# A change to a kernel

A Trainium2 kernel in raw Bass. Each change is traced through the code before it is run; then its result is given, and at the end why.

## The inputs

From the reference program:

~~~python
kernel_name = 'mk_xattn_ffn_d2_seqx_r8_9ae9b9'
~~~

The reference program's inputs, by name, type and shape:

~~~text
x: float32 [8, 128, 128]
ctx_1024: float32 [8, 128, 128]
mask_1x1xSxS2_bk1: bool [1, 1, 128, 128]
L0_xattn_Wq: float32 [128, 128]
L0_xattn_bq: float32 [128]
L0_xattn_Wk: float32 [128, 128]
L0_xattn_bk: float32 [128]
L0_xattn_Wv: float32 [128, 128]
L0_xattn_bv: float32 [128]
L0_xattn_Wo: float32 [128, 128]
L0_xattn_bo: float32 [128]
L0_xattn_rpe_table: float32 [32, 16]
L0_ffn_U1: float32 [128, 32]
L0_ffn_V1: float32 [32, 512]
L0_ffn_b1: float32 [512]
L0_ffn_U2: float32 [512, 32]
L0_ffn_V2: float32 [32, 128]
L0_ffn_b2: float32 [128]
L1_xattn_Wq: float32 [16, 128, 8]
L1_xattn_bq: float32 [16, 8]
L1_xattn_Wk: float32 [16, 128, 8]
L1_xattn_bk: float32 [16, 8]
L1_xattn_Wv: float32 [16, 128, 8]
L1_xattn_bv: float32 [16, 8]
L1_xattn_Wo: float32 [128, 128]
L1_xattn_bo: float32 [128]
L1_ffn_gate_w: float32 [16, 128]
L1_ffn_w_gate: float32 [16, 128, 64]
L1_ffn_w_up: float32 [16, 128, 64]
L1_ffn_w_down: float32 [16, 64, 128]
L1_ffn_sw_gate: float32 [128, 64]
L1_ffn_sw_up: float32 [128, 64]
L1_ffn_sw_down: float32 [64, 128]
~~~

## The kernel

This version passes the check below. Parts that the changes do not touch are left out, as marked.

~~~python
from contextlib import ExitStack
import numpy as np
import concourse.bass as bass
from concourse import mybir
F32 = mybir.dt.float32
BF16 = mybir.dt.bfloat16
U8 = mybir.dt.uint8
ACT = mybir.ActivationFunctionType
ALU = mybir.AluOpType
AX = mybir.AxisListType
BATCH, SEQ, D = 8, 128, 128
HEADS, DK = 16, 8
HALF = HEADS // 2
PAIRS = BATCH // 2
TOK = 2 * SEQ
FF, RANK = 512, 32
FCH = FF // 128
EXPERTS, HID, TOPK = 16, 64, 8
ECH = EXPERTS * HID // 128
BUCKETS, MAX_DISTANCE = 32, 512
REL = 2 * SEQ - 1
MASKED = float(2 ** 100)
# ... lines 23 to 25 left out
Q_PART = (0, 0, 0, 1, 1, 2)
K_PART = (0, 1, 2, 0, 1, 0)
PRODS = len(Q_PART)
HROWS = PRODS * DK
SROWS = 2 * HROWS
QROWS = SROWS + 3
VW = 32
def bass_xattn_ffn_moe(nc, x_d, ctx_d, mask_d, wqk_d, wv_d, wo_d, bqk_d, bv_d, rows_d, table_d, u1t_d, v1_d, b1_d,
                       u2t_d, v2_d, gate_d, wg_d, wu_d, wd_d, swd_d, ident_d, onehot_d, expsel_d, out_d):
    rel_d = nc.dram_tensor("rel_bias_scratch", (HEADS, REL + 1), F32, kind="Internal").ap()
    with ExitStack() as ctx:
# ... lines 37 to 39 left out
        def sem(name):
            if name not in sems:
                sems[name] = ctx.enter_context(nc.semaphore(name))
            return sems[name]
        def after(eng, name, p, n=None, of=1):
            n = of if n is None else n
            v = p * of + n
            if not (isinstance(v, int) and v <= 0):
                eng.wait_ge(sem(name), v)
        def before(eng, name, p, of=1):
            if not (isinstance(p, int) and p == 0):
                eng.wait_ge(sem(name), p * of)
        bank = [ctx.enter_context(nc.psum_tensor(f"bank{i}", [128, 512], F32)) for i in range(8)]
        Y_BANK = bank[7]
        FRONT = ["xcT", "k0", "k1", "q0", "v0", "v1"]
        LATE = (["xn3T", "logit", "combT", "shared", "C10", "C11", "nmT10", "nmT11", "o1"]
# ... lines 56 to 68 stand in the diff
            if isinstance(turn, str):
                return [u for u in BODY[ring] if u in LATE]
            skip = LATE if isinstance(turn, int) and turn == 0 else FRONT if isinstance(turn, int) and turn == PAIRS - 1 else []
            return [u for u in BODY[ring] if u not in skip]
        def number(ring, name, turn):
# ... lines 74 to 76 left out
            if isinstance(turn, str) and turn == "setup":
                return n % k, n // k
            if isinstance(turn, int) and turn == 0:
                n += len(SETUP[ring])
                return n % k, n // k
            n += len(SETUP[ring]) + len(uses(ring, 0))
# ... lines 83 to 86 left out
        def fill(pe, ring, name, turn):
            k, n = number(ring, name, turn)
            if not (isinstance(n, int) and n == 0):
                pe.wait_ge(sem(f"{ring}_free{k}"), n)
            return BANKS[ring][k]
        def filled(ins, ring, name, turn):
            ins.then_inc(sem(f"{ring}_full{number(ring, name, turn)[0]}"), 1)
        def read(eng, ring, name, turn):
            k, n = number(ring, name, turn)
            eng.wait_ge(sem(f"{ring}_full{k}"), n + 1)
            return BANKS[ring][k]
        def free(ins, ring, name, turn):
            ins.then_inc(sem(f"{ring}_free{number(ring, name, turn)[0]}"), 1)
        def freed(eng, ring, name, turn):
            k, n = number(ring, name, turn)
            eng.wait_ge(sem(f"{ring}_free{k}"), n + 1)
        wqk = sb("wqk", [128, 2, 2, D])
        wv = sb("wv", [128, 2, D])
        wo = sb("wo", [128, 2, D])
        bqk = sb("bqk", [128, 4])
# ... lines 107 to 111 left out
        u1t = sb("u1t", [RANK, D])
        v1 = sb("v1", [RANK, FF])
        b1 = sb("b1", [128, FCH])
        u2t = sb("u2t", [RANK, FF])
        v2 = sb("v2", [RANK, D])
        w1 = sb("w1", [128, FF])
        w2 = sb("w2", [128, FCH, D])
        gate = sb("gate", [EXPERTS, D])
        gsq = sb("gsq", [EXPERTS, D])
        gss = sb("gss", [EXPERTS, 2])
        gateT = sb("gateT", [128, EXPERTS])
# ... lines 123 to 126 left out
        ident = sb("ident", [128, 128])
        identb = sb("identb", [128, 128], BF16)
        expsel = sb("expsel", [3 * EXPERTS, ECH, 128], BF16)
        mask8 = sb("mask8", [SEQ, SEQ], U8)
        maskn = sb("maskn", [SEQ, SEQ])
        relrow = sb("relrow", [HEADS, REL + 1])
        biasq = sb("biasq", [SEQ, HALF, 2, SEQ])
        half = sb("half", [128, 4])
# ... lines 135 to 141 left out
        xcT = sb("xcT_sb", [128, 2, TOK])
# ... lines 143 to 150 left out
        kf = sb("kf", [128, 2, TOK])
        kr = sb("kr", [128, 2, TOK])
        ksp = sb("ksp", [128, 3, 2, TOK], BF16)
        qz = [sb(f"qz{l}", [QROWS, HALF, 2, TOK], BF16) for l in range(2)]
        kst = [sb(f"kst{l}", [QROWS, HALF, TOK], BF16) for l in range(2)]
# ... lines 156 to 172 left out
        expself = fw[0:3 * EXPERTS].rearrange("p a t -> p (a t)").rearrange("p (c u) -> p c u", c=ECH)
# ... lines 174 to 189 left out
        combT = sb("combT_sb", [3 * EXPERTS, TOK], BF16)
# ... lines 191 to 196 left out
        def _(sp):
            def load_pair(p):
                sp.dma_start(x0[:], x_d[bass.ds(2 * p, 2)].rearrange("b s d -> s b d")).then_inc(sem("x0_in"), 16)
                sp.dma_start(cx[:], ctx_d[bass.ds(2 * p, 2)].rearrange("b s d -> s b d")).then_inc(sem("cx_in"), 16)
            def stack_q(l, p):
                after(sp, f"q_split{l}", p)
                for n, part in enumerate(Q_PART):
                    for hh in range(2):
                        r = 2 * DK * n + DK * hh
                        sp.dma_start(qz[l][r:r + DK, :, hh, :],
                                     qsp[64 * hh:64 * hh + 64, part, l, :]).then_inc(sem(f"qz{l}_in"), 16)
            def stack_k(l, p):
                for n, part in enumerate(K_PART):
                    r = 2 * DK * n
                    sp.dma_start(kst[l][r:r + 2 * DK, :, :], ksp[:, part, l, :]).then_inc(sem(f"kst{l}_in"), 16)
            def max_rows(b, turn):
# ... lines 213 to 230 stand in the diff
            freed(sp, "m", "rel0", "setup")
            sp.dma_start(rel_d, relrow[:]).then_inc(sem("stored"), 16)
            sp.wait_ge(sem("stored"), 16)
            for hh in range(2):
# ... lines 235 to 245 stand in the diff
            after(sp, "k_split1", 0)
            sp.dma_start(wg[:], wg_d).then_inc(sem("moe_in"), 16)
            sp.dma_start(wu[:], wu_d).then_inc(sem("moe_in"), 16)
            sp.dma_start(wd[:], wd_d).then_inc(sem("moe_in"), 16)
            sp.dma_start(swd[:], swd_d).then_inc(sem("moe_in"), 16)
            def store(p, first):
                after(sp, "xout", p, of=2)
                sp.dma_start(out_d[bass.ds(first, 2)].rearrange("b s d -> s b d"), xout[:]).then_inc(sem("stored"), 16)
            def body(i):
                first = isinstance(i, int) and i == 0
                last = isinstance(i, int) and i == PAIRS - 1
                out_row = 2 * (i - 1) if isinstance(i, int) else sp.snap(2 * i - 2)
                if not last:
# ... lines 259 to 283 left out
        def _(pool):
            def power(n, p):
                after(pool, f"ve{n}", p)
                pool.tensor_tensor(rstd[:, n, :], ve[:, n, :], half[:, 0:2], ALU.pow).then_inc(sem(f"rstd{n}"), 1)
            def residual(n, src):
                pool.tensor_tensor(res[n][:], src[:], rowb[:, n], ALU.add).then_inc(sem(f"res{n}"), 1)
# ... lines 290 to 294 left out
            def split_k(l, p, turn):
# ... lines 296 to 299 left out
                pool.tensor_tensor(kr[:, l], kf[:, l], ksp[:, 0, l], ALU.subtract).then_inc(sem(f"k_rest{l}"), 1)
                after(pool, f"k_mid{l}", p)
                pool.tensor_tensor(ksp[:, 2, l], kr[:, l], ksp[:, 1, l], ALU.subtract).then_inc(sem(f"k_split{l}"), 1)
            def add_value_bias(l, p, turn):
                if l == 0:
                    freed(pool, "m", "v1", turn)
                elif not (isinstance(turn, int) and turn == 0):
                    read(pool, "m", "C11", turn)
                pool.tensor_tensor(va[:, l, :, :, 0:DK],
                                   vf[:].rearrange("p (b l h d) -> p b l h d", b=2, l=2, d=DK)[:, :, l],
                                   bvb[:].rearrange("p b (l h d) -> p b l h d", l=2, d=DK)[:, :, l],
                                   ALU.add).then_inc(sem(f"va{l}"), 1)
            def router_norm(p):
                after(pool, "ss_clamped", p)
                pool.tensor_tensor(rn[:], sc[:], half[:, 0:2], ALU.pow).then_inc(sem("rn"), 1)
# ... lines 315 to 325 stand in the diff
            pool.wait_ge(sem("va_cleared"), 1)
            add_value_bias(0, 0, "setup")
            def body(i):
                first = isinstance(i, int) and i == 0
                last = isinstance(i, int) and i == PAIRS - 1
# ... lines 331 to 341 stand in the diff
                if not last:
                    residual(0, x0)
                    split_k(1, i + 1, i)
                    add_value_bias(0, i + 1, i)
                power(2, i)
# ... lines 347 to 352 left out
            power(3, PAIRS - 1)
            router_norm(PAIRS - 1)
        @block.scalar
        def _(act):
            def copy_turned(dst, name, turn):
                src = read(act, "m", name, turn)
                free(act.activation(dst, src[:, 0:TOK], ACT.Copy), "m", name, turn)
            def copy_front(turn):
                src = read(act, "m", "xcT", turn)
                free(act.activation(xcT[:], src[:], ACT.Copy), "m", "xcT", turn)
            def project_q(l, p, turn):
                src = read(act, "m", f"q{l}", turn)[:, 0:TOK]
                before(act, f"qz{l}_in", p, of=2 * PRODS * 16)
                scale = SCALE if l else -SCALE
                act.activation(qf[:, l], src, ACT.Identity, bias=bqs[:, l:l + 1], scale=scale)
                free(act.activation(qsp[:, 0, l], src, ACT.Identity, bias=bqs[:, l:l + 1], scale=scale),
                     "m", f"q{l}", turn)
# ... lines 370 to 383 stand in the diff
                act.activation(ksp[:, 0, 1], kf[:, 1], ACT.Copy).then_inc(sem("k_top1"), 1)
            def middle_k(l, p):
                after(act, f"k_rest{l}", p)
                act.activation(ksp[:, 1, l], kr[:, l], ACT.Copy).then_inc(sem(f"k_mid{l}"), 1)
            def copy_v(p, turn):
                for b in range(2):
                    src = read(act, "m", f"v{b}", turn)
                    if b == 0:
                        before(act, "va1", p)
                    free(act.activation(vf[:, b * TOK:(b + 1) * TOK], src[:, 0:TOK], ACT.Copy), "m", f"v{b}", turn)
            def max_turned(b, turn):
                src = read(act, "m", f"nmT1{b}", turn)
                v = src[:].bitcast(BF16)[0:3 * HEADS, 0:SEQ]
                free(act.activation(nmT[:, b], v, ACT.Copy), "m", f"nmT1{b}", turn)
            def weights(b, c, i):
                after(act, f"mx0{b}", i, c + 1, 4)
                for s in range(4 * c, 4 * c + 4):
                    ins = act.activation(es[:, b, s], es[:, b, s], ACT.Exp, bias=mx[:, 0, b, s:s + 1], scale=-1.0)
                ins.then_inc(sem(f"p0{b}"), 1)
# ... lines 403 to 414 stand in the diff
                    free(act.activation(pt[:, 1, b, 4 * c:4 * c + 4, :], src[:], ACT.Exp), "t", f"T1{b}{c}", turn)
            def gelu_input(n, i):
                src = read(act, "m", f"ff{n}", i)
                for k in range(2):
                    f = 2 * n + k
                    ins = act.activation(fv[:, f], src[:, k * TOK:(k + 1) * TOK], ACT.Identity, bias=b1[:, f:f + 1])
                free(ins, "m", f"ff{n}", i)
                freed(act, "m", f"ff{n}", i)
                act.activation(fs[:, 2 * n:2 * n + 2], fv[:, 2 * n:2 * n + 2], ACT.Square, scale=GELU_A ** 0.5)\
# ... lines 424 to 428 left out
            def router_squares(p):
                after(act, "xn3", p, of=2)
                for b in range(2):
                    act.activation(sq[:, b], xn[3][:, b], ACT.Square, accum_out=ss[:, b:b + 1]).then_inc(sem("ss"), 1)
# ... lines 433 to 435 left out
            def copy_comb(turn):
                src = read(act, "m", "combT", turn)
                v = src[:].bitcast(BF16)[0:3 * EXPERTS, 0:TOK]
                free(act.activation(combT[:], v, ACT.Copy), "m", "combT", turn)
            def gate_tanh(c, p, turn):
                if c >= 4:
                    after(act, "ga", p, c - 3, ECH + 1)
                if c < ECH:
                    src, rows = read(act, "s", f"gu{c}", turn), 128
                else:
                    src, rows = read(act, "m", "shared", turn), HID
                act.activation(gth[0:rows, c % 4], src[0:rows, 0:TOK], ACT.Tanh, scale=0.5).then_inc(sem("gth"), 1)
# ... lines 448 to 487 stand in the diff
                if not last:
                    copy_v(i + 1, i)
# ... lines 490 to 502 stand in the diff
                gelu_tanh(0, i)
                gelu_tanh(1, i)
                if not first:
                    for c in range(2, 6):
                        gate_tanh(c, p, i)
                copy_turned(xnT[2][:], "xn2T", i)
                project_q(1, i, i)
                if not first:
                    gate_tanh(6, p, i)
                middle_q(1, i)
                if not first:
                    for c in range(7, ECH + 1):
                        gate_tanh(c, p, i)
# ... lines 516 to 532 left out
        def _(dve):
            def variance(n, src, p):
# ... lines 535 to 537 left out
                dve.tensor_copy(dummy[:, 1:2], half[:, 0:1]).then_inc(sem("wait_carried"), 1)
# ... lines 539 to 541 left out
                dve.tensor_scalar(ve[:, n], mv[:, n, :, 1], LN_EPS, None, ALU.add).then_inc(sem(f"ve{n}"), 1)
            def normalize(n, src, p):
                after(dve, f"rstd{n}", p)
                for b in range(2):
                    dve.tensor_scalar(xn[n][:, b], src[:, b], mv[:, n, b, 0:1], rstd[:, n, b:b + 1],
                                      ALU.subtract, ALU.mult).then_inc(sem(f"xn{n}"), 1)
# ... lines 548 to 560 left out
            def row_max1(b, p, turn):
                for c in range(4):
                    src = read(dve, "s", f"S1{b}{c}", turn)
                    free(dve.tensor_reduce(mx[:, 1, b, 4 * c:4 * c + 4], src[:].rearrange("p (h k) -> p h k", h=4),
                                           AX.X, ALU.max), "s", f"S1{b}{c}", turn)
                for c in (2, 3):
                    freed(dve, "s", f"S1{b}{c}", turn)
                to, src, rest = nm[:, b], mx[:, 1, b], mr[:, b]
                dve.tensor_scalar(to[:, 0], src, -1.0, None, ALU.mult).then_inc(sem("nm_a"), 1)
                after(dve, "nm_a", p, b + 1, 2)
                dve.scalar_tensor_tensor(rest, src, -1.0, to[:, 0], ALU.mult, ALU.subtract).then_inc(sem("nm_b"), 1)
                after(dve, "nm_b", p, b + 1, 2)
                dve.tensor_copy(to[:, 1], rest).then_inc(sem("nm_c"), 1)
                after(dve, "nm_c", p, b + 1, 2)
                dve.tensor_tensor(to[:, 2], rest, to[:, 1], ALU.subtract).then_inc(sem(f"nm1{b}"), 1)
# ... lines 576 to 597 left out
            def gelu_argument(n, i):
                after(dve, "fsq", i, n + 1, 2)
                h = slice(2 * n, 2 * n + 2)
                dve.scalar_tensor_tensor(fw[:, h], fs[:, h], 1.0, fv[:, h], ALU.add, ALU.mult).then_inc(sem("fw"), 1)
            def gelu_output(n, i):
                after(dve, "ftanh", i, n + 1, 2)
                h = slice(2 * n, 2 * n + 2)
                dve.scalar_tensor_tensor(fh[:, h], fs[:, h], 1.0, fv[:, h], ALU.add, ALU.mult).then_inc(sem("fh"), 1)
# ... lines 606 to 614 left out
            def router_best(p, turn):
# ... lines 616 to 622 left out
                dve.tensor_copy(dummy[:, 2:3], half[:, 0:1]).then_inc(sem("wait_carried"), 1)
# ... lines 624 to 626 left out
                dve.tensor_copy(dummy[:, 3:4], half[:, 0:1]).then_inc(sem("wait_carried"), 1)
# ... lines 628 to 631 left out
            def router_weights(p):
                after(dve, "sel", p)
                after(dve, "th", p)
                dve.scalar_tensor_tensor(sw[:], th[:], 1.0, sel[:], ALU.add, ALU.mult).then_inc(sem("sw"), 1)
                after(dve, "sw", p)
                dve.tensor_reduce(sws[:], sw[:], AX.X, ALU.add).then_inc(sem("sws"), 1)
# ... lines 638 to 651 left out
            def gated(c, p, turn):
                rows = 128 if c < ECH else HID
                after(dve, "gth", p, c + 1, ECH + 1)
                src = read(dve, "s", f"gu{c}", turn) if c < ECH else read(dve, "m", "shared", turn)
                dve.scalar_tensor_tensor(ga[0:rows, c % 2], gth[0:rows, c % 4], 1.0, src[0:rows, 0:TOK],
                                         ALU.add, ALU.mult).then_inc(sem("ga"), 1)
                after(dve, "ga", p, c + 1, ECH + 1)
                if c < ECH:
                    free(dve.tensor_tensor(gb[:, c % 4], ga[:, c % 2], src[:, TOK:2 * TOK], ALU.mult),
                         "s", f"gu{c}", turn)
                else:
                    after(dve, "down", p, c - 1, ECH + 1)
                    free(dve.scalar_tensor_tensor(hT[0:rows, c % 2], ga[0:rows, c % 2], 0.5,
                                                  src[0:rows, TOK:2 * TOK], ALU.mult, ALU.mult), "m", "shared", turn)
            def weighted(c, p, turn):
                freed(dve, "s", f"gu{c}", turn)
                if c >= 2:
                    after(dve, "down", p, c - 1, ECH + 1)
                src = read(dve, "t", f"cb{c}", turn)
                free(dve.tensor_tensor(hT[:, c % 2], gb[:, c % 4], src[:, 0:TOK], ALU.mult), "t", f"cb{c}", turn)
            def output(p):
                dve.wait_ge(sem("stored"), 16 * (p + 1))
                after(dve, "down", p, of=ECH + 1)
                for b in range(2):
                    dve.tensor_tensor(xout[:, b], Y_BANK[:, b * D:(b + 1) * D], xs[3][:, b], ALU.add)\
                       .then_inc(sem("xout"), 1)
            dve.memset(nmw[:], 0.0).then_inc(sem("pads"), 1)
            dve.memset(cspw[:], 0.0).then_inc(sem("pads"), 1)
            dve.wait_ge(sem("half"), 1)
# ... lines 681 to 689 stand in the diff
            dve.wait_ge(sem("ident_in"), 16)
            dve.tensor_copy(identb[:], ident[:]).then_inc(sem("identb"), 1)
            dve.wait_ge(sem("gsq"), 1)
# ... lines 693 to 727 stand in the diff
                    variance(3, xs[3], p)
                    normalize(3, xs[3], p)
                context(0, i, i)
# ... lines 731 to 737 left out
                if not first:
                    router_weights(p)
                    gated(0, p, i)
# ... lines 741 to 768 left out
            row_max1(0, p, "tail")
            row_max1(1, p, "tail")
            context(1, p, "tail")
            add_residual(1, p, "tail")
            variance(3, xs[3], p)
            normalize(3, xs[3], p)
            router_clamp(p)
# ... lines 776 to 784 stand in the diff
            def turn_tokens(n, name, i, turn):
                after(pe, f"xn{n}", i, of=2)
                dst = fill(pe, "m", name, turn)
                for b in range(2):
                    ins = pe.transpose(dst[:, b * SEQ:(b + 1) * SEQ], xn[n][:, b], ident[:])
                filled(ins, "m", name, turn)
            def turn_front(p, turn):
                after(pe, "xn0", p, of=2)
                after(pe, "cx_in", p, of=16)
                dst = fill(pe, "m", "xcT", turn)
                for k, src in enumerate((xn[0], cx)):
                    for b in range(2):
# ... lines 797 to 808 stand in the diff
                ins = pe.matmul(dst[:, 0:TOK], wqk[:, l, 0], xnT[2][:] if l else xcT[:, 0], start=True, stop=True)
                filled(ins, "m", f"q{l}", turn)
            def value_rows(b, turn):
                dst = fill(pe, "m", f"v{b}", turn)
                filled(pe.matmul(dst[:, 0:TOK], xcT[:, 1, b * SEQ:(b + 1) * SEQ], wv[:], start=True, stop=True),
                       "m", f"v{b}", turn)
            def scores(l, b, cs, p, turn):
                if b == 0 and 0 in cs:
                    after(pe, f"kst{l}_in", p, of=PRODS * 16)
                    after(pe, f"qz{l}_in", p, of=2 * PRODS * 16)
                for c in cs:
                    dst = fill(pe, "s", f"S{l}{b}{c}", turn)
# ... lines 821 to 831 left out
            def turn_weights0(b, cs, i):
                for c in cs:
                    after(pe, f"p0{b}", i, c + 1, 4)
                    dst = fill(pe, "t", f"T0{b}{c}", i)
                    for s in range(4):
                        ins = pe.transpose(dst[:, s * SEQ:(s + 1) * SEQ], es[:, b, 4 * c + s], ident[:])
                    filled(ins, "t", f"T0{b}{c}", i)
# ... lines 839 to 884 left out
            def logits(turn):
# ... lines 886 to 890 left out
                filled(ins, "m", "logit", turn)
            def gate_up(c, turn):
                ring, name = ("s", f"gu{c}") if c < ECH else ("m", "shared")
                rows = 128 if c < ECH else HID
                dst = fill(pe, ring, name, turn)
                for k, w in enumerate((wg, wu)):
                    ins = pe.matmul(dst[0:rows, k * TOK:(k + 1) * TOK], w[:, c * 128:c * 128 + rows], xnT[3][:],
                                    start=True, stop=True)
                filled(ins, ring, name, turn)
            def turn_weights(p, turn):
                after(pe, "csp", p, of=3)
                dst = fill(pe, "m", "combT", turn)
# ... lines 903 to 909 stand in the diff
            def down(c, p, turn):
                rows = 128 if c < ECH else HID
                freed(pe, *(("t", f"cb{c}") if c < ECH else ("m", "shared")), turn)
                for b in range(2):
                    ins = pe.matmul(Y_BANK[:, b * D:(b + 1) * D], hT[0:rows, c % 2, b * SEQ:(b + 1) * SEQ],
# ... lines 915 to 950 stand in the diff
                last = isinstance(i, int) and i == PAIRS - 1
                scores(0, 0, range(4), i, i)
                turn_weights0(0, (0, 1), i)
                if not first:
                    scores(1, 0, (0, 1), p, i)
# ... lines 956 to 982 stand in the diff
                values(0, 0, i, i)
                values(0, 1, i, i)
                if not first:
                    turn_tokens(3, "xn3T", p, i)
                if not last:
# ... lines 988 to 990 left out
                if not last:
                    value_rows(1, i)
                attention_out(0, i, i)
                if not first:
                    gate_up(0, i)
                    gate_up(1, i)
                turn_tokens(1, "xn1T", i, i)
                ffn_up(0, i)
# ... lines 999 to 1017 stand in the diff
            with pe.Fori(1, PAIRS - 1) as i:
                body(i)
            body(PAIRS - 1)
            p = PAIRS - 1
            scores(1, 0, range(4), p, "tail")
            scores(1, 1, (0, 1), p, "tail")
            turn_max(0, p, "tail")
            scores(1, 1, (2, 3), p, "tail")
            scores1_turned(0, p, "tail")
            turn_max(1, p, "tail")
            values(1, 0, p, "tail")
            scores1_turned(1, p, "tail")
            values(1, 1, p, "tail")
            attention_out(1, p, "tail")
            turn_tokens(3, "xn3T", p, "tail")
            logits("tail")
# ... lines 1034 to 1043 stand in the diff
    f = np.maximum(behind, 1).astype(np.float32)
    large = exact + (np.log(f / np.float32(exact)) / np.float32(np.log(MAX_DISTANCE / exact))
                     * np.float32(BUCKETS - exact)).astype(np.int32)
    bucket = np.where(behind < exact, behind, np.minimum(large, BUCKETS - 1))
    out = np.zeros((BUCKETS, REL + 1), np.float32)
    out[bucket, np.arange(REL)] = 1.0
    return out
def expert_selector():
    out = np.zeros((3, EXPERTS, ECH, 128), np.float32)
    for e in range(EXPERTS):
        first = e * HID
        out[:, e, first // 128, first % 128:first % 128 + HID] = 1.0
    return out.reshape(3 * EXPERTS, ECH, 128)
# ... lines 1057 to 1099 left out
~~~

## The check

Each version is built for the chip and then run in the instruction-level simulator with its race detector on. The run must end, and the outputs must be finite and agree with the reference within bounds. A version can fail by a data race, a semaphore race, a deadlock, NaN or inf, wrong values, a read of memory that it has not written, or a refusal by the build. The simulator fills memory that was never written with NaN and refuses most reads of bytes that still belong to an earlier tile.

## Change 1, to the kernel above

~~~diff
--- before.py
+++ after.py
@@ -56,13 +56,13 @@
                 + [f"{n}{c}" for n in ("gu", "cb") for c in range(ECH)]
                 + [f"{n}1{b}{c}" for n in "ST" for b in range(2) for c in range(4)])
         BODY = {
-            "m": ["xcT", "nmT10", "k0", "k1", "q0", "nmT11", "C10", "C11", "o1", "C00", "C01", "xn3T",
+            "m": ["nmT10", "nmT11", "xcT", "C10", "k0", "C11", "k1", "q0", "o1", "C00", "C01", "xn3T",
                   "v0", "logit", "v1", "o0", "xn1T", "ff0", "ff1", "combT", "ffy", "xn2T", "q1", "shared"],
             "s": [f"S{lb}{c}" for lb in ("00", "10", "11", "01") for c in range(4)] + [f"gu{c}" for c in range(ECH)],
             "t": [f"T{lb}{c}" for lb in ("00", "10", "11", "01") for c in range(4)] + [f"cb{c}" for c in range(ECH)],
         }
         BANKS = {"m": bank[4:7], "s": bank[0:2], "t": bank[2:4]}
-        SETUP = {"m": ["w1", "w2", "rel0", "gateT"] + FRONT, "s": [], "t": []}
+        SETUP = {"m": ["xcT", "rel0", "k0", "k1", "q0", "v0", "v1", "w1", "w2", "gateT"], "s": [], "t": []}
         def uses(ring, turn):
             if isinstance(turn, str) and turn == "setup":
                 return SETUP[ring]
@@ -213,18 +213,14 @@
                 freed(sp, "m", f"nmT1{b}", turn)
                 sp.dma_start(qz[1][SROWS:QROWS, :, :, b * SEQ:(b + 1) * SEQ],
                              nmT[:, b, :]).then_inc(sem(f"max1{b}_in"), 16)
+            load_pair(0)
             sp.dma_start(ident[:], ident_d).then_inc(sem("ident_in"), 16)
-            load_pair(0)
-            sp.dma_start(wqk[:], wqk_d).then_inc(sem("proj_in"), 16)
-            sp.dma_start(wv[:], wv_d).then_inc(sem("proj_in"), 16)
+            sp.dma_start(wqk[:], wqk_d).then_inc(sem("wqk_in"), 16)
             sp.dma_start(bqk[:], bqk_d).then_inc(sem("bqk_in"), 16)
             sp.dma_start(table[:], table_d).then_inc(sem("rel_in"), 16)
             sp.dma_start(onehot[:], onehot_d).then_inc(sem("rel_in"), 16)
+            sp.dma_start(wv[:], wv_d).then_inc(sem("wv_in"), 16)
             sp.dma_start(mask8[:], mask_d).then_inc(sem("mask_in"), 16)
-            sp.dma_start(u1t[:], u1t_d).then_inc(sem("ffw_in"), 16)
-            sp.dma_start(v1[:], v1_d).then_inc(sem("ffw_in"), 16)
-            sp.dma_start(u2t[:], u2t_d).then_inc(sem("ffw_in"), 16)
-            sp.dma_start(v2[:], v2_d).then_inc(sem("ffw_in"), 16)
             sp.dma_start(gate[:], gate_d).then_inc(sem("gate_in"), 16)
             sp.dma_start(bvb[:], bv_d.partition_broadcast(128)).then_inc(sem("bias_in"), 16)
             sp.dma_start(rowb[:], rows_d.partition_broadcast(128)).then_inc(sem("bias_in"), 16)
@@ -235,11 +231,14 @@
                 src = bass.AP(tensor=rel_d.tensor, offset=HALF * hh * (REL + 1),
                               ap=[[1, SEQ], [REL + 1, HALF], [1, SEQ]])
                 sp.dma_start(biasq[:, :, hh, :], src).then_inc(sem("biasq_in"), 16)
-            sp.wait_ge(sem("stacks_cleared"), 2)
-            sp.wait_ge(sem("kst_ones"), 2)
             after(sp, "k_split0", 0)
             stack_k(0, 0)
+            sp.wait_ge(sem("stacks_cleared"), 2)
             stack_q(0, 0)
+            sp.dma_start(u1t[:], u1t_d).then_inc(sem("ffw_in"), 16)
+            sp.dma_start(v1[:], v1_d).then_inc(sem("ffw_in"), 16)
+            sp.dma_start(u2t[:], u2t_d).then_inc(sem("ffw_in"), 16)
+            sp.dma_start(v2[:], v2_d).then_inc(sem("ffw_in"), 16)
             sp.dma_start(b1[:], b1_d).then_inc(sem("b1_in"), 16)
             sp.dma_start(expself[:], expsel_d).then_inc(sem("expsel_in"), 16)
             sp.dma_start(wo[:], wo_d).then_inc(sem("wo_in"), 16)
@@ -315,11 +314,11 @@
             pool.memset(half[:], -0.5).then_inc(sem("half"), 1)
             pool.wait_ge(sem("half"), 1)
             power(0, 0)
-            pool.wait_ge(sem("gss"), 1)
-            pool.tensor_tensor(gss[:, 1:2], gss[:, 0:1], half[0:EXPERTS, 0:1], ALU.pow).then_inc(sem("gate_norm"), 1)
             split_k(0, 0, "setup")
             split_q(0, 0, "setup")
             split_k(1, 0, "setup")
+            pool.wait_ge(sem("gss"), 1)
+            pool.tensor_tensor(gss[:, 1:2], gss[:, 0:1], half[0:EXPERTS, 0:1], ALU.pow).then_inc(sem("gate_norm"), 1)
             pool.wait_ge(sem("bias_in"), 32)
             after(pool, "x0_in", 0, of=16)
             residual(0, x0)
@@ -331,11 +330,13 @@
                 p = i - 1
                 if not last:
                     power(0, i + 1)
+                add_value_bias(1, i, i)
+                if not first:
+                    power(3, p)
+                if not last:
                     split_k(0, i + 1, i)
                     split_q(0, i + 1, i)
-                add_value_bias(1, i, i)
-                if not first:
-                    power(3, p)
+                if not first:
                     router_norm(p)
                 power(1, i)
                 residual(1, xs[1])
@@ -370,14 +371,13 @@
             def middle_q(l, p):
                 after(act, f"q_rest{l}", p)
                 act.activation(qsp[:, 1, l], qr[:, l], ACT.Copy).then_inc(sem(f"q_mid{l}"), 1)
-            def project_k(p, turn):
-                bias = lambda l: bqk[:, 2 * l + 1:2 * l + 2]
-                src = read(act, "m", "k0", turn)
-                before(act, "kst0_in", p, of=PRODS * 16)
-                act.activation(kf[:, 0], src[:, 0:TOK], ACT.Identity, bias=bias(0))
-                free(act.activation(ksp[:, 0, 0], src[:, 0:TOK], ACT.Identity, bias=bias(0)), "m", "k0", turn)
-                src = read(act, "m", "k1", turn)
-                free(act.activation(kf[:, 1], src[:, 0:TOK], ACT.Identity, bias=bias(1)), "m", "k1", turn)
+            def project_k(l, p, turn):
+                src = read(act, "m", f"k{l}", turn)[:, 0:TOK]
+                bias = bqk[:, 2 * l + 1:2 * l + 2]
+                if l == 0:
+                    before(act, "kst0_in", p, of=PRODS * 16)
+                    act.activation(ksp[:, 0, 0], src, ACT.Identity, bias=bias)
+                free(act.activation(kf[:, l], src, ACT.Identity, bias=bias), "m", f"k{l}", turn)
             def top_k1(p, turn):
                 before(act, "kst1_in", p, of=PRODS * 16)
                 freed(act, "m", "k1", turn)
@@ -403,12 +403,6 @@
             def copy_weights(b, c, i):
                 src = read(act, "t", f"T0{b}{c}", i)
                 free(act.activation(pt[:, 0, b, 4 * c:4 * c + 4, :], src[:], ACT.Copy), "t", f"T0{b}{c}", i)
-            def softmax0(b, i):
-                weights(b, 0, i)
-                for c in range(1, 4):
-                    weights(b, c, i)
-                    copy_weights(b, c - 1, i)
-                copy_weights(b, 3, i)
             def softmax1(b, turn):
                 for c in range(4):
                     src = read(act, "t", f"T1{b}{c}", turn)
@@ -448,40 +442,52 @@
             act.wait_ge(sem("bqk_in"), 16)
             act.activation(bqs[:, 0:1], bqk[:, 0:1], ACT.Copy, scale=-SCALE)
             act.activation(bqs[:, 1:2], bqk[:, 2:3], ACT.Copy, scale=SCALE).then_inc(sem("bqs"), 1)
-            act.wait_ge(sem("gate_in"), 16)
-            act.activation(gsq[:], gate[:], ACT.Square, accum_out=gss[:, 0:1]).then_inc(sem("gsq"), 1)
             act.wait_ge(sem("bqs"), 1)
             copy_front("setup")
-            project_k(0, "setup")
+            project_k(0, 0, "setup")
+            project_k(1, 0, "setup")
             project_q(0, 0, "setup")
             middle_k(0, 0)
             middle_q(0, 0)
             top_k1(0, "setup")
             middle_k(1, 0)
+            act.wait_ge(sem("gate_in"), 16)
+            act.activation(gsq[:], gate[:], ACT.Square, accum_out=gss[:, 0:1]).then_inc(sem("gsq"), 1)
             copy_v(0, "setup")
             act.wait_ge(sem("b1_in"), 16)
             def body(i):
                 p = i - 1
                 first = isinstance(i, int) and i == 0
                 last = isinstance(i, int) and i == PAIRS - 1
-                softmax0(0, i)
-                if not last:
-                    copy_front(i)
+                weights(0, 0, i)
+                for c in range(1, 4):
+                    weights(0, c, i)
+                    copy_weights(0, c - 1, i)
+                copy_weights(0, 3, i)
                 if not first:
                     max_turned(0, i)
-                if not last:
-                    project_k(i + 1, i)
-                    project_q(0, i + 1, i)
-                if not first:
                     max_turned(1, i)
                     softmax1(0, i)
                 if not last:
+                    copy_front(i)
+                if not first:
+                    softmax1(1, i)
+                if not last:
+                    project_k(0, i + 1, i)
+                weights(1, 0, i)
+                weights(1, 1, i)
+                copy_weights(1, 0, i)
+                if not last:
+                    project_k(1, i + 1, i)
+                    project_q(0, i + 1, i)
+                weights(1, 2, i)
+                copy_weights(1, 1, i)
+                weights(1, 3, i)
+                copy_weights(1, 2, i)
+                copy_weights(1, 3, i)
+                if not last:
                     middle_k(0, i + 1)
-                if not first:
-                    softmax1(1, i)
-                if not last:
                     middle_q(0, i + 1)
-                softmax0(1, i)
                 if not first:
                     router_squares(p)
                     copy_turned(xnT[3][:], "xn3T", i)
@@ -490,13 +496,13 @@
                 if not first:
                     router_tanh(p, i)
                     gate_tanh(0, p, i)
+                    gate_tanh(1, p, i)
                 copy_turned(xnT[1][:], "xn1T", i)
                 if not last:
                     top_k1(i + 1, i)
                 gelu_input(0, i)
                 gelu_input(1, i)
                 if not first:
-                    gate_tanh(1, p, i)
                     copy_comb(i)
                 if not last:
                     middle_k(1, i + 1)
@@ -681,9 +687,18 @@
             after(dve, "x0_in", 0, of=16)
             variance(0, x0, 0)
             normalize(0, x0, 0)
-            for l in range(2):
-                dve.memset(qz[l][:], 0.0).then_inc(sem("stacks_cleared"), 1)
-                dve.memset(kst[l][64:QROWS], 1.0).then_inc(sem("kst_ones"), 1)
+            dve.memset(qz[0][:], 0.0).then_inc(sem("stacks_cleared"), 1)
+            src = read(dve, "m", "rel0", "setup")
+            free(dve.tensor_scalar(relrow[:], src[0:HEADS, 0:REL + 1], -1.0, None, ALU.mult), "m", "rel0", "setup")
+            dve.wait_ge(sem("mask_in"), 16)
+            dve.tensor_scalar(maskn[:], mask8[:], MASKED, None, ALU.mult).then_inc(sem("maskn"), 1)
+            dve.memset(qz[1][:], 0.0).then_inc(sem("stacks_cleared"), 1)
+            dve.memset(kst[1][64:QROWS], 1.0).then_inc(sem("kst_ones"), 1)
+            dve.wait_ge(sem("maskn"), 1)
+            dve.wait_ge(sem("biasq_in"), 32)
+            v = biasq[:].rearrange("p a b k -> p (a b) k")
+            dve.tensor_tensor(v, v, maskn[:].unsqueeze(1).broadcast_to([SEQ, HEADS, SEQ]), ALU.add)\
+               .then_inc(sem("masked"), 1)
             dve.memset(va[:], 0.0).then_inc(sem("va_zeros"), 1)
             dve.wait_ge(sem("va_zeros"), 1)
             dve.memset(va[:, :, :, :, DK:DK + 1], 1.0).then_inc(sem("va_cleared"), 1)
@@ -693,35 +708,30 @@
             dve.tensor_scalar(gss[:, 0:1], gss[:, 0:1], L2_EPS * L2_EPS, None, ALU.max).then_inc(sem("gss"), 1)
             dve.wait_ge(sem("gate_norm"), 1)
             dve.tensor_scalar(gsq[:], gate[:], gss[:, 1:2], None, ALU.mult).then_inc(sem("gate_normed"), 1)
-            dve.wait_ge(sem("mask_in"), 16)
-            dve.tensor_scalar(maskn[:], mask8[:], MASKED, None, ALU.mult).then_inc(sem("maskn"), 1)
-            free(dve.tensor_copy(w1[:], read(dve, "m", "w1", "setup")[:]), "m", "w1", "setup")
-            free(dve.tensor_scalar(w2[:], read(dve, "m", "w2", "setup")[:].rearrange("p (n d) -> p n d", n=FCH),
-                                   0.5, None, ALU.mult), "m", "w2", "setup")
-            src = read(dve, "m", "rel0", "setup")
-            free(dve.tensor_scalar(relrow[:], src[0:HEADS, 0:REL + 1], -1.0, None, ALU.mult), "m", "rel0", "setup")
-            free(dve.tensor_copy(gateT[:], read(dve, "m", "gateT", "setup")[:, 0:EXPERTS]), "m", "gateT", "setup")
-            dve.wait_ge(sem("expsel_in"), 16)
-            dve.tensor_copy(expsel[:], expself[:]).then_inc(sem("expsel"), 1)
-            dve.wait_ge(sem("biasq_in"), 32)
-            v = biasq[:].rearrange("p a b k -> p (a b) k")
-            dve.tensor_tensor(v, v, maskn[:].unsqueeze(1).broadcast_to([SEQ, HEADS, SEQ]), ALU.add)\
-               .then_inc(sem("masked"), 1)
             dve.wait_ge(sem("masked"), 1)
             dve.wait_ge(sem("pads"), 2)
+            def finish_weights():
+                free(dve.tensor_copy(w1[:], read(dve, "m", "w1", "setup")[:]), "m", "w1", "setup")
+                free(dve.tensor_scalar(w2[:], read(dve, "m", "w2", "setup")[:].rearrange("p (n d) -> p n d", n=FCH),
+                                       0.5, None, ALU.mult), "m", "w2", "setup")
+                free(dve.tensor_copy(gateT[:], read(dve, "m", "gateT", "setup")[:, 0:EXPERTS]), "m", "gateT", "setup")
+                dve.wait_ge(sem("expsel_in"), 16)
+                dve.tensor_copy(expsel[:], expself[:]).then_inc(sem("expsel"), 1)
             def body(i):
                 p = i - 1
                 first = isinstance(i, int) and i == 0
                 last = isinstance(i, int) and i == PAIRS - 1
                 row_max0(0, i)
+                if not first:
+                    row_max1(0, p, i)
+                    row_max1(1, p, i)
                 if not last:
                     after(dve, "x0_in", i + 1, of=16)
                     variance(0, x0, i + 1)
                     normalize(0, x0, i + 1)
-                if not first:
-                    row_max1(0, p, i)
-                    row_max1(1, p, i)
                 row_max0(1, i)
+                if first:
+                    finish_weights()
                 if not first:
                     context(1, p, i)
                     add_residual(1, p, i)
@@ -776,9 +786,11 @@
             router_best(p, "tail")
             router_weights(p)
             gated(0, p, "tail")
-            for c in range(1, ECH + 1):
+            gated(1, p, "tail")
+            for c in range(2, ECH + 1):
+                weighted(c - 2, p, "tail")
                 gated(c, p, "tail")
-                weighted(c - 1, p, "tail")
+            weighted(ECH - 1, p, "tail")
             output(p)
         @block.tensor
         def _(pe):
@@ -797,12 +809,10 @@
                         t = (2 * k + b) * SEQ
                         ins = pe.transpose(dst[:, t:t + SEQ], src[:, b], ident[:])
                 filled(ins, "m", "xcT", turn)
-            def keys(turn):
+            def keys(l, turn):
                 freed(pe, "m", "xcT", turn)
-                for l in range(2):
-                    dst = fill(pe, "m", f"k{l}", turn)
-                    filled(pe.matmul(dst[:, 0:TOK], wqk[:, l, 1], xcT[:, 1], start=True, stop=True),
-                           "m", f"k{l}", turn)
+                dst = fill(pe, "m", f"k{l}", turn)
+                filled(pe.matmul(dst[:, 0:TOK], wqk[:, l, 1], xcT[:, 1], start=True, stop=True), "m", f"k{l}", turn)
             def queries(l, turn):
                 freed(pe, "m", "xn2T" if l else "xcT", turn)
                 dst = fill(pe, "m", f"q{l}", turn)
@@ -903,7 +913,6 @@
                 for b in range(2):
                     ins = pe.transpose(dst[:].bitcast(BF16)[:, b * SEQ:(b + 1) * SEQ], cspw[:, b], identb[:])
                 filled(ins, "m", "combT", turn)
-                freed(pe, "m", "combT", turn)
             def spread(c, turn):
                 dst = fill(pe, "t", f"cb{c}", turn)
                 filled(pe.matmul(dst[:, 0:TOK], expsel[:, c], combT[:], start=True, stop=True), "t", f"cb{c}", turn)
@@ -915,36 +924,34 @@
                                     wd[:, c] if c < ECH else swd[:], start=(c == 0 and b == 0), stop=(c == ECH),
                                     skip_group_check=True)
                 ins.then_inc(sem("down"), 1)
-            def chunk(c, p, turn):
-                if c + 2 <= ECH:
-                    gate_up(c + 2, turn)
-                    if c + 2 < ECH:
-                        spread(c + 2, turn)
-                down(c, p, turn)
-            pe.wait_ge(sem("ffw_in"), 64)
-            dst = fill(pe, "m", "w1", "setup")
-            filled(pe.matmul(dst[:], u1t[:], v1[:], start=True, stop=True), "m", "w1", "setup")
-            dst = fill(pe, "m", "w2", "setup")
-            for n in range(FCH):
-                ins = pe.matmul(dst[:, n * D:(n + 1) * D], u2t[:, n * 128:(n + 1) * 128], v2[:], start=True, stop=True)
-            filled(ins, "m", "w2", "setup")
+            pe.wait_ge(sem("ident_in"), 16)
+            turn_front(0, "setup")
             pe.wait_ge(sem("rel_in"), 32)
             dst = fill(pe, "m", "rel0", "setup")
             ins = pe.matmul(dst[0:HEADS, 0:REL + 1], table[:], onehot[:], start=True, stop=True)
             filled(ins, "m", "rel0", "setup")
-            pe.wait_ge(sem("ident_in"), 16)
-            pe.wait_ge(sem("gate_normed"), 1)
-            dst = fill(pe, "m", "gateT", "setup")
-            filled(pe.transpose(dst[:, 0:EXPERTS], gsq[:], ident[0:EXPERTS, 0:EXPERTS]), "m", "gateT", "setup")
-            turn_front(0, "setup")
-            pe.wait_ge(sem("proj_in"), 32)
-            keys("setup")
+            pe.wait_ge(sem("wqk_in"), 16)
+            keys(0, "setup")
+            keys(1, "setup")
             queries(0, "setup")
+            pe.wait_ge(sem("wv_in"), 16)
             value_rows(0, "setup")
             value_rows(1, "setup")
-            pe.wait_ge(sem("identb"), 1)
-            pe.wait_ge(sem("wo_in"), 16)
-            pe.wait_ge(sem("kst_ones"), 2)
+            def finish_weights():
+                pe.wait_ge(sem("ffw_in"), 64)
+                dst = fill(pe, "m", "w1", "setup")
+                filled(pe.matmul(dst[:], u1t[:], v1[:], start=True, stop=True), "m", "w1", "setup")
+                dst = fill(pe, "m", "w2", "setup")
+                for n in range(FCH):
+                    ins = pe.matmul(dst[:, n * D:(n + 1) * D], u2t[:, n * 128:(n + 1) * 128], v2[:],
+                                    start=True, stop=True)
+                filled(ins, "m", "w2", "setup")
+                pe.wait_ge(sem("gate_normed"), 1)
+                dst = fill(pe, "m", "gateT", "setup")
+                filled(pe.transpose(dst[:, 0:EXPERTS], gsq[:], ident[0:EXPERTS, 0:EXPERTS]), "m", "gateT", "setup")
+                pe.wait_ge(sem("identb"), 1)
+                pe.wait_ge(sem("wo_in"), 16)
+                pe.wait_ge(sem("kst_ones"), 1)
             def body(i):
                 p = i - 1
                 first = isinstance(i, int) and i == 0
@@ -956,27 +963,30 @@
                 turn_weights0(0, (2, 3), i)
                 if not first:
                     scores(1, 0, (2, 3), p, i)
-                if not last:
-                    turn_front(i + 1, i)
-                if not first:
                     scores(1, 1, (0, 1), p, i)
                     turn_max(0, p, i)
                     scores(1, 1, (2, 3), p, i)
-                if not last:
-                    keys(i)
-                    queries(0, i)
                 scores(0, 1, (0, 1), i, i)
+                if first:
+                    finish_weights()
                 if not first:
                     turn_max(1, p, i)
                     scores1_turned(0, p, i)
+                if not last:
+                    turn_front(i + 1, i)
                 scores(0, 1, (2, 3), i, i)
                 if not first:
                     values(1, 0, p, i)
                     scores1_turned(1, p, i)
-                turn_weights0(1, (0,), i)
+                if not last:
+                    keys(0, i)
                 if not first:
                     values(1, 1, p, i)
-                turn_weights0(1, (1, 2), i)
+                turn_weights0(1, (0, 1), i)
+                if not last:
+                    keys(1, i)
+                    queries(0, i)
+                turn_weights0(1, (2,), i)
                 if not first:
                     attention_out(1, p, i)
                 turn_weights0(1, (3,), i)
@@ -999,19 +1009,34 @@
                 ffn_up(1, i)
                 if not first:
                     turn_weights(p, i)
+                    gate_up(2, i)
+                    freed(pe, "m", "combT", i)
                     spread(0, i)
                     spread(1, i)
-                    chunk(0, p, i)
-                    chunk(1, p, i)
+                    gate_up(3, i)
+                    down(0, p, i)
+                    spread(2, i)
+                    down(1, p, i)
+                    spread(3, i)
+                    gate_up(4, i)
                 ffn_down(i)
                 if not first:
-                    chunk(2, p, i)
-                    chunk(3, p, i)
+                    down(2, p, i)
+                    gate_up(5, i)
+                    spread(4, i)
                 turn_tokens(2, "xn2T", i, i)
+                if not first:
+                    down(3, p, i)
+                    spread(5, i)
                 queries(1, i)
                 if not first:
-                    for c in range(4, ECH + 1):
-                        chunk(c, p, i)
+                    for c in range(6, ECH):
+                        gate_up(c, i)
+                        down(c - 2, p, i)
+                        spread(c, i)
+                    gate_up(ECH, i)
+                    for c in range(ECH - 2, ECH + 1):
+                        down(c, p, i)
             body(0)
             pe.wait_ge(sem("moe_in"), 64)
             pe.wait_ge(sem("expsel"), 1)
@@ -1034,10 +1059,17 @@
             gate_up(0, "tail")
             gate_up(1, "tail")
             turn_weights(p, "tail")
+            gate_up(2, "tail")
+            freed(pe, "m", "combT", "tail")
             spread(0, "tail")
             spread(1, "tail")
-            for c in range(ECH + 1):
-                chunk(c, p, "tail")
+            for c in range(3, ECH + 3):
+                if c <= ECH:
+                    gate_up(c, "tail")
+                down(c - 3, p, "tail")
+                if c - 1 < ECH:
+                    spread(c - 1, "tail")
+            down(ECH, p, "tail")
 def bucket_onehot():
     behind = np.maximum(np.arange(REL) - (SEQ - 1), 0)
     exact = BUCKETS // 2
~~~

### Trace

1. Hunks in order.
   - `BODY["m"]` is reordered and `SETUP["m"]` now ends in w1, w2, gateT. This renumbers banks 4–6 and the `m_full`/`m_free` counts.
   - SP: `load_pair(0)` comes first, `proj_in` splits into `wqk_in` and `wv_in`, the ffw loads move later, and the `kst_ones` wait goes.
   - Pool: the gate norm moves later in setup, and `add_value_bias`/`power(3)` move earlier in the body.
   - ACT: `project_k` is split per l, `softmax0` is inlined, and the front and softmax work is reordered.
   - DVE setup: the kst[0] memset goes. rel0, mask and bias work moves earlier. w1/w2/gateT/expsel go into `finish_weights`, called in body(0).
   - DVE body and tail: `row_max1` moves earlier, and `gated`/`weighted` are skewed.
   - PE: `keys` is split per l, `finish_weights` moves into body(0), the front moves later, and the `chunk` calls are unrolled.

2. Does PE's fill order match the m ring? In a middle trip PE issues `turn_max(0)`, `turn_max(1)`, `turn_front`, `values(1,0)`, `keys(0)`, `values(1,1)`, `keys(1)`, `queries(0)`, `attention_out(1)`. That is nmT10, nmT11, xcT, C10, k0, C11, k1, q0, o1, exactly as listed. The rest of the list is unchanged. It still has 24 entries, a multiple of 3 banks. The tail gives nmT10, nmT11, C10, C11, o1, xn3T, logit, combT, shared, which agrees with the filter on LATE.

3. s and t rings: S00, S10, S11, S01 then gu0..gu7 on PE; T00, T10, T11, T01 then cb0..cb7. ECH = 16*64/128 = 8, and `range(6, ECH)` supplies 6 and 7. Both orders hold.

4. Setup numbering on m, with three banks: xcT 0, rel0 1, k0 2, k1 3, q0 4, v0 5, v1 6, w1 7, w2 8, gateT 9. By `return n % k, n // k`, bank index 1 carries rel0, q0, w1, index 2 carries k0, v0, w2, and index 0 carries xcT, k1, v1, gateT. PE's setup matches: `turn_front`, rel0, keys, queries, values. Then `finish_weights` runs in body(0) before any other m fill, so the numbering itself is consistent.

5. Turn 0 on m: LATE removes nmT10 and nmT11, so xcT is first, and `n += len(SETUP[ring])` makes it n = 10. Its bank is 10 % 3 = 1 with count 10 // 3 = 3. Thus `fill(pe, "m", "xcT", 0)` executes `pe.wait_ge(sem("m_free1"), 3)`. The three frees on that bank are rel0 (DVE, setup), q0 (ACT `project_q`, setup), and w1.

6. Who frees w1, and when? Only `free(dve.tensor_copy(w1[:], read(dve, "m", "w1", "setup")[:]), "m", "w1", "setup")`, inside DVE's `finish_weights`. In body(0) DVE runs `row_max0(0, 0)`, `variance`/`normalize` for pair 1, `row_max0(1, i)`, and only then `if first: finish_weights()`.

7. What does `row_max0(1, 0)` need? Its body is among the omitted lines. The printed users fix its contract: `weights(b, c, i)` waits `after(act, f"mx0{b}", i, c + 1, 4)`, four counts for one b, each for four heads, and `row_max1` reads `S1{b}{c}` for c in 0..3. Maxima for slots 8–15 (`s` in `weights`) of batch 1 can only come from S01 chunks 2 and 3. So DVE must wait on the fills of S012 and S013.

8. PE in body(0) runs `scores(0, 0, range(4))`, the T00 transposes, `scores(0, 1, (0, 1), i, i)`, `finish_weights()`, `turn_front(i + 1, i)`, and then `scores(0, 1, (2, 3), i, i)`. The w1, w2 and gateT fills need q0, v0 and v1 freed, all by ACT in setup, so they issue. `gate_normed` comes from DVE's setup. `turn_front(1, 0)` needs xn0 of pair 1, which DVE normalizes before `row_max0(1)`, and cx of pair 1. It then meets `m_free1 >= 3`.

9. Values at that point: `m_free1` is 2 (rel0, q0). PE waits for DVE's copy of w1. DVE waits inside `row_max0(1, 0)` for S012, which PE issues only after `turn_front`. Could another queue break the tie? ACT can only drain S01 chunks 0 and 1 through `weights(1, 0)` and `weights(1, 1)`; it never frees w1. Moreover ACT's `copy_front(0)`, earlier in its stream, waits for the xcT fill that PE has not made. Pool and SP increment no `m_free1`. The cycle is closed on every schedule.

10. Did the old order have it? There w1, w2, rel0 and gateT were freed in DVE's setup, before body(0), so no body fill depended on a free placed behind `row_max0`.

11. kst[0] rows 96–98: previously ones, now nobody writes them; `stack_k(0, 0)` covers rows 0–95. Does `scores(0, ...)` read them? Maxima go only into `qz[1][SROWS:QROWS]`, so l = 0 may use just SROWS rows. The matmul lines are left out, so this stays open. If it does read them, it would fail ahead of the deadlock.

12. kst[1] rows 64–98: the memset increments `kst_ones`, and SP no longer waits on it before stacking. It waits `stacks_cleared` for 2, whose second increment is the qz[1] memset issued just before. Whether `stack_k(1, 0)` is ordered by a later wait lies in omitted SP lines. That is a possible race, not shown.

13. Other moved reads: `wv_in` is waited before `value_rows`; `ffw_in` 64 before w1; `ident_in` before `turn_front`. The gate chain runs ACT gsq, DVE gss, Pool gate_norm after `split_k(1)`, and DVE gate_normed. It has no back edge, as `split_k(1)` needs only ACT's `top_k1` and `middle_k(1)`, both placed before gsq. The kf/ksp pair in `project_k(0)` has the free on its last read of k0. All of these hold.

14. Down pipeline: hT and ga have two slots, gb four. `weighted(c)` waits `down` c-1 and PE issues downs in order, while `gate_tanh` for c >= 4 waits ga c-3. No cycle shows there.

15. Ranking: the cycle of steps 5–9 is certain in the first trip, while steps 11 and 12 rest on unseen lines. The forecast is that the kernel stops in body(0), PE waiting on `m_free1` and DVE on the S01 chunk 2 fill.

Verdict before the run: it deadlocks (chance of passing: 4 in 100).

### Result

The version deadlocked.

~~~text
DeadlockException: Deadlock detected!
simulate(): machine quiescent with 54 timeline(s) still parked — deadlock:
  core 0 I-1037: parked on SemWait { wait: SyncWait { sync_type: semaphore, id: 180, ant_name: Some("s_full0"), wait_mode: sem_ge_imm, wait_value: Some(4), wait_reg: None }, receive_overhead_ns: 7 }
  core 0 I-106: parked on SemWait { wait: SyncWait { sync_type: semaphore, id: 125, ant_name: Some("s_full1"), wait_mode: sem_ge_imm, wait_value: Some(4), wait_reg: None }, receive_overhead_ns: 0 }
  core 0 I-2024: parked on SemWait { wait: SyncWait { sync_type: semaphore, id: 110, ant_name: Some("m_free1"), wait_mode: sem_ge_imm, wait_value: Some(3), wait_reg: None }, receive_overhead_ns: 29 }
[cut]
~~~

## Trying a fix

Steps 5 to 9 found this: `m_free1` >= 3 is PE's xcT fill; `s_full0` >= 4 awaits S012, `s_full1` >= 4 S013. The message is cut. DVE must free w1 before `row_max0(1, i)`. Step 12's missing `kst_ones` wait is restored as well.

~~~diff
--- before.py
+++ after.py
@@ -235,4 +235,5 @@
             stack_k(0, 0)
             sp.wait_ge(sem("stacks_cleared"), 2)
+            sp.wait_ge(sem("kst_ones"), 1)
             stack_q(0, 0)
             sp.dma_start(u1t[:], u1t_d).then_inc(sem("ffw_in"), 16)
@@ -730,7 +731,7 @@
                     variance(0, x0, i + 1)
                     normalize(0, x0, i + 1)
-                row_max0(1, i)
                 if first:
                     finish_weights()
+                row_max0(1, i)
                 if not first:
                     context(1, p, i)
~~~

PE reaches its weight fills after S010 and S011, which need only `row_max0(0, i)`, so DVE's copies can free w1, w2 and gateT before S012 is wanted. The `kst_ones` increment comes before DVE's `biasq_in` wait, so SP gains no cycle. The open risk is step 11: left-out score lines may read unwritten rows of `kst[0]`. A later race in the reordered body may also show. A pass is somewhat likelier than not. Chance of passing: 66 in 100.

The patched version passed the check.

The run confirms the cure in the simulator; a chip was not tried. "DVE must free w1 before" is too strong: issuing S012 and S013 before `turn_front` is another place. "need only `row_max0(0, i)`" is false: PE's path also waits for ACT's copies of T00. Both readings guess at the left-out `row_max0`. The added `kst_ones` wait, untested alone, may be extra order. In the first trip the `expsel_in` wait now stands ahead of `row_max0(1, i)`.

## Why change 1 failed

The rule comes from the code: `fill` waits for every earlier free of its bank. Before the change w1's free stood in DVE's setup, ahead of `body(0)`, so it could not stand behind `row_max0(1, i)`. These are the kernel's own semaphore waits, so a chip would hang too (not run); the Trainium skill's hang page lists an unsatisfiable set of waits as a usual cause.

The trace in hindsight. The forecast was right, and steps 5 to 9 decided it.

Step 9, "ACT can only drain S01 chunks 0 and 1", is false: `weights` works on `es`, frees no s bank, and for batch 1 stands behind the parked `copy_front`.

Step 10, "no body fill depended on a free placed behind `row_max0`", is false: the old `row_max1` stood behind `row_max0(0, i)` and freed the S1 chunks. The true point is that w1's free stood before `body(0)`.

Step 7 inferred the omitted `row_max0`; step 13's "needs only" rests on omitted lines of `split_k`.

The patched version keeps the code of step 11, which therefore does not fail in the simulator. As a read of memory that it has not written fails the check and the patched version passed, the left-out score lines seem not to read those rows. It adds an SP wait at the place of step 12, so its run does not tell whether the missing wait was a race.

To carry over. When setup fills of a ring move into the first trip, compute which later fill waits for each of their frees, and check that the freeing engine reaches that free before any wait on work queued behind that fill.
